# A change to a kernel

A Trainium2 kernel in raw Bass. Each change is traced through the code before it is run; then its result is given, and at the end why.

## The inputs

From the reference program:

~~~python
kernel_name = 'mk_macaron_d2_jaxref_r8_4ea749'
~~~

The reference program's inputs, by name, type and shape:

~~~text
L0_attn_x: float32 [8, 256, 128]
L0_attn_time_decay: float32 [128]
L0_attn_time_first: float32 [128]
L0_attn_W_tm: float32 [128, 384]
L0_attn_g1: float32 [128]
L0_attn_b1: float32 [128]
L0_attn_tmk: float32 [1, 1, 128]
L0_attn_tmv: float32 [1, 1, 128]
L0_attn_tmr: float32 [1, 1, 128]
L0_attn_W_cm: float32 [128, 512]
L0_attn_W_cp: float32 [512, 128]
L0_attn_g2: float32 [128]
L0_attn_b2: float32 [128]
L0_attn_cmk: float32 [1, 1, 128]
L0_attn_cmr: float32 [1, 1, 128]
L0_ffn_w_router: float32 [128, 8]
L0_ffn_fc1_w: float32 [8, 128, 256]
L0_ffn_fc2_w: float32 [8, 128, 128]
L0_ffn_gate_w: float32 [128, 256]
L0_ffn_up_w: float32 [128, 256]
L0_ffn_down_w: float32 [256, 128]
L1_attn_W_in: float32 [256, 128]
L1_attn_W_dt: float32 [16, 128]
L1_attn_b_dt: float32 [16]
L1_attn_W_B: float32 [1024, 128]
L1_attn_W_C: float32 [1024, 128]
L1_attn_W_out: float32 [128, 128]
L1_attn_A_log: float32 [16]
L1_ffn_w12: float32 [8, 256, 128]
L1_ffn_w3: float32 [8, 128, 128]
L1_ffn_shared_w1: float32 [512, 128]
L1_ffn_shared_w2: float32 [512, 128]
L1_ffn_shared_w3: float32 [128, 512]
L1_ffn_router_w: float32 [8, 128]
L1_ffn_expert_bias: float32 [8]
~~~

## The kernel

This version passes the check below. Parts that the changes do not touch are left out, as marked.

~~~python
from contextlib import ExitStack
import concourse.bass as bass
# ... lines 3 to 8 stand in the diff
U32 = mybir.dt.uint32
P = 128
BATCH, SEQ = 8, 256
TOKENS = BATCH * SEQ
TILES = TOKENS // P
BT = 4
BLK = BT * P
NBLK = TILES // BT
# ... lines 17 to 19 left out
class Count:
    def __init__(self, sem):
        self.sem = sem
        self.base = 0
    def at(self, value):
        least = value if isinstance(value, int) else value.min_val
        assert least + self.base > 0
        return value + self.base
class FfnWeights:
    def __init__(self, sb, tag, shared):
        self.shared = shared
        self.units = shared + EXPERTS
        self.up = [sb(f"{tag}_up{s}", [P, self.units, 2, P], F32R) for s in ("hi", "lo")]
        self.down = [sb(f"{tag}_down{s}", [P, self.units, P], F32R) for s in ("hi", "lo")]
        self.router = [sb(f"{tag}_router{s}", [P, EXPERTS], F32R) for s in ("hi", "lo")]
# ... lines 35 to 44 left out
        for (shape, parts, hi, lo), raw, (count, total) in zip(self.jobs, self.raws, self.arrived):
# ... lines 46 to 51 left out
def split_hi(nc, act, c, job):
    (shape, parts, hi, lo), raw, (count, total) = job
    act.wait_ge(count.sem, count.at(total))
    nc.scalar.copy(hi, raw).then_inc(c["raw_hi"].sem, 1)
def split_lo(nc, dve, c, job, k):
    (shape, parts, hi, lo), raw, arrived = job
    dve.wait_ge(c["raw_hi"].sem, c["raw_hi"].at(k + 1))
    nc.vector.tensor_tensor(lo, raw, hi.bitcast(F32), ALU.subtract).then_inc(c["raw_lo"].sem, 1)
def three_pass(pe, out, weights, moving, start, stop):
    pe.matmul(out, weights[0], moving[0], start=start, stop=False)
    pe.matmul(out, weights[0], moving[1], start=False, stop=False)
    return pe.matmul(out, weights[1], moving[0], start=False, stop=stop)
class Start:
    def __init__(self, nc, c, norm, x, xt, ident, half):
        self.nc, self.c, self.norm, self.x, self.xt, self.ident, self.half = (
            nc, c, norm, x, xt, ident, half)
# ... lines 68 to 76 left out
    def scale(self, pool):
        c, norm = self.c, self.norm
        pool.wait_ge(c["moments"].sem, c["moments"].at(NBLK + 1))
        self.nc.gpsimd.tensor_scalar(norm["veps"][:], norm["moments"][:, :, 1], LN_EPS, None, ALU.add).then_inc(c["veps"].sem, 1)
        pool.wait_ge(c["veps"].sem, c["veps"].at(NBLK + 1))
        self.nc.gpsimd.tensor_tensor(norm["rstd"][:], norm["veps"][:], self.half[:, 0:BT], ALU.pow).then_inc(c["rstd"].sem, 1)
# ... lines 83 to 95 left out
    def high(self, act, bank):
        c = self.c
        act.wait_ge(c["xt"].sem, c["xt"].at(NBLK + 1))
        self.nc.scalar.copy(self.xt[0][:, 0:BLK], bank).then_inc(c["xhi"].sem, 1)
    def low(self, dve, bank):
        c = self.c
        dve.wait_ge(c["xhi"].sem, c["xhi"].at(NBLK + 1))
        self.nc.vector.tensor_tensor(self.xt[1][:, 0:BLK], bank, self.xt[0][:, 0:BLK].bitcast(F32),
                                     ALU.subtract).then_inc(c["xlo"].sem, 1)
def ffn_phase(nc, tag, counts, spare, sb, ps, x, xt, consts, w, softmax, expert_bias, gate_dram, norm,
# ... lines 106 to 121 left out
    with ExitStack() as ctx:
# ... lines 123 to 157 left out
        def _(pe):
            def up(n, u):
# ... lines 160 to 164 left out
                three_pass(pe, ps_a[:, u % 2], [t[:, u, 0] for t in w.up], xs, True, True).then_inc(c["a"].sem, 1)
                pe.wait_ge(c["p1"].sem, c["p1"].at(g - 1))
                three_pass(pe, ps_b[:, u % 2], [t[:, u, 1] for t in w.up], xs, True, True).then_inc(c["b"].sem, 1)
# ... lines 168 to 174 left out
            def head(n, step):
# ... lines 176 to 181 left out
                if step == 1:
# ... lines 183 to 185 left out
                    three_pass(pe, ps_l[0:EXPERTS, :], [t[:] for t in w.router], xs, True, True).then_inc(c["lg"].sem, 1)
                if step == 2:
                    pe.wait_ge(c["lgs"].sem, c["lgs"].at(n + 1))
                    pe.sem_inc(spare["pe"], 1)
# ... lines 190 to 196 left out
                                 consts["ident"][:]).then_inc(c["gt"].sem, 1)
# ... lines 198 to 266 left out
                    act.wait_ge(c["gt"].sem, c["gt"].at(n + 1))
# ... lines 268 to 483 left out
        def _(sp):
            def rows(n):
# ... lines 486 to 517 left out
def rwkv_phase(nc, counts, spare, sb, ps, x, xt, consts, w, v):
# ... lines 519 to 525 left out
    with ExitStack() as ctx:
        def tiles(name, shape, dt=F32):
            return [ctx.enter_context(sb(f"rw_{name}{h}", shape, dt)) for h in range(2)]
# ... lines 529 to 547 left out
        ba, bv, bc = ([ctx.enter_context(ps(f"rw_{n}{h}", [P, BLK], F32)) for h in range(2)] for n in ("ba", "bv", "bc"))
# ... lines 549 to 551 left out
        ident = consts["ident"]
# ... lines 553 to 707 left out
        def _(dve):
# ... lines 709 to 729 left out
            def mix(name, h, i):
                m = i * 2 + h
                q, bank, xp, dst = {"k": (0, ba, xpk, key), "v": (1, bv, xpv, val), "r": (2, bc, xpr, rg)}[name]
# ... lines 733 to 777 left out
            def blend2(h, m):
                dve.wait_ge(c["r_q2"].sem, c["r_q2"].at(m + 1))
                V.scalar_tensor_tensor(out=t2[h][:], in0=t1[h][:], scalar=0.5, in1=val[h][:],
                                       op0=ALU.mult, op1=ALU.add).then_inc(c["r_y"].sem, 1)
            def receptance(h, m):
                dve.wait_ge(c["r_y"].sem, c["r_y"].at(m + 1))
                dve.wait_ge(c["r_tr"].sem, c["r_tr"].at(m + 1))
                V.scalar_tensor_tensor(out=t1[h][:], in0=rg[h][:], scalar=1.0, in1=t2[h][:],
                                       op0=ALU.add, op1=ALU.mult).then_inc(c["r_ry"].sem, 1)
            def add_x(h, m):
                dve.wait_ge(c["r_ry"].sem, c["r_ry"].at(m + 1))
                V.scalar_tensor_tensor(out=mid(x2[h]), in0=t1[h][:], scalar=0.5, in1=mid(y0[h]),
                                       op0=ALU.mult, op1=ALU.add).then_inc(c["r_x2"].sem, 1)
            def wrap_x(h, m):
                dve.wait_ge(c["r_x2"].sem, c["r_x2"].at(m + 1))
                V.tensor_copy(x2[h][:, :, 0:1], x2[h][:, :, SEQ:T1]).then_inc(c["r_x2w"].sem, 1)
            def ln2_stats(h, m):
# ... lines 795 to 799 left out
                dve.sem_inc(spare["dve"], 1)
# ... lines 801 to 809 left out
            def low2(h, m):
                dve.wait_ge(c["r_zh2"].sem, c["r_zh2"].at(m + 1))
                V.tensor_tensor(blk(xt[1], m), zf[h][:], blk(xt[0], m).bitcast(F32), ALU.subtract).then_inc(c["r_zl2"].sem, 1)
                dve.wait_ge(c["r_xp2"].sem, c["r_xp2"].at(m + 1))
                V.scalar_tensor_tensor(out=xpr[h][:], in0=zf[h][:], scalar=v["cmr"], in1=xpr[h][:],
                                       op0=ALU.mult, op1=ALU.add).then_inc(c["r_rr"].sem, 1)
            def channel(i):
                for j in range(4):
                    for h in range(2):
# ... lines 819 to 821 left out
                        V.scalar_tensor_tensor(out=xpv[h][:], in0=(ba[h], bv[h])[j % 2][:], scalar=v["cmk"], in1=xpk[h][:],
                                               op0=ALU.mult, op1=ALU.add).then_inc(c["r_kx"].sem, 1)
# ... lines 824 to 830 left out
                for h in range(2):
                    dve.wait_ge(c["r_sh"].sem, c["r_sh"].at(slot(i, 3, h)))
                    V.tensor_tensor(slo[h][:, 1], sqs[h][1], shi[h][:, 1].bitcast(F32), ALU.subtract).then_inc(c["r_sl"].sem, 1)
            def gated(h, m):
                dve.wait_ge(c["r_vv"].sem, c["r_vv"].at((m - h) * 4 + (7 + h)))
                dve.wait_ge(c["r_tr2"].sem, c["r_tr2"].at(m + 1))
                V.scalar_tensor_tensor(out=t1[h][:], in0=rg[h][:], scalar=1.0, in1=seqs(bc[h]),
                                       op0=ALU.add, op1=ALU.mult).then_inc(c["r_g"].sem, 1)
                dve.wait_ge(c["r_g"].sem, c["r_g"].at(m + 1))
                V.scalar_tensor_tensor(out=t4[h][:], in0=t1[h][:], scalar=0.5, in1=mid(x2[h]),
                                       op0=ALU.mult, op1=ALU.add).then_inc(c["r_o"].sem, 1)
            def add_out(h, m):
                dve.wait_ge(c["r_ot"].sem, c["r_ot"].at(m + 1))
                xb = x[:, bass.ts(m, BT)]
                V.tensor_tensor(xb, tok((b1, b2)[h]), xb, ALU.add).then_inc(c["r_out"].sem, 1)
# ... lines 846 to 906 left out
        def _(pool):
            G = nc.gpsimd
            half = consts["minus_half"]
            def ln_scale(n):
                some = slice(n * BT, n * BT + BT)
                r, var, half = rs1[:, :, some], mom1[:, some, 1], consts["minus_half"][:, some]
                if n == 0:
                    pool.wait_ge(c["r_mom"].sem, c["r_mom"].at(1))
                pool.sem_inc(spare["pool"], 1)
                G.tensor_scalar(r[:, 0], var, LN_EPS, None, ALU.add).then_inc(c["r_c1"].sem, 1)
                pool.wait_ge(c["r_c1"].sem, c["r_c1"].at(3 * n + 1))
                G.tensor_tensor(r[:, 1], r[:, 0], half, ALU.pow)
                G.tensor_scalar(r[:, 2], r[:, 0], LN_EPS, None, ALU.mult).then_inc(c["r_c1"].sem, 1)
                pool.wait_ge(c["r_c1"].sem, c["r_c1"].at(3 * n + 2))
                G.tensor_tensor(r[:, 3], r[:, 2], var, ALU.add).then_inc(c["r_c1"].sem, 1)
                pool.wait_ge(c["r_c1"].sem, c["r_c1"].at(3 * n + 3))
                G.tensor_tensor(r[:, 4], r[:, 3], half, ALU.pow).then_inc(c["r_rs"].sem, 1)
            def below_max(h, m):
                pool.wait_ge(c["r_M"].sem, c["r_M"].at(m + 1))
                G.tensor_tensor(t2[h][:], key[h][:], mid(mx[h]), ALU.subtract).then_inc(c["r_dk"].sem, 1)
            def below_peak(h, m):
                pool.wait_ge(c["r_pm"].sem, c["r_pm"].at(m + 1))
                G.tensor_tensor(t2[h][:], key[h][:], t4[h][:], ALU.subtract).then_inc(c["r_a2"].sem, 1)
            def bonus(h, m):
                pool.wait_ge(c["r_bb"].sem, c["r_bb"].at(m + 1))
                G.tensor_tensor(t3[h][:], prev(bb[h]), key[h][:], ALU.subtract).then_inc(c["r_du"].sem, 1)
            def ln2_scale(h, m):
                r = rs[h]
                pool.wait_ge(c["r_mom2"].sem, c["r_mom2"].at(m + 1))
                pool.sem_inc(spare["pool"], 1)
                G.tensor_scalar(r[:, 0], mom[h][:, :, 1], LN_EPS, None, ALU.add).then_inc(c["r_c2"].sem, 1)
                pool.wait_ge(c["r_c2"].sem, c["r_c2"].at(m + 1))
                G.tensor_tensor(r[:, 1], r[:, 0], half[:, 0:BT], ALU.pow).then_inc(c["r_rs2"].sem, 1)
            def square_lo(i):
                for j in range(3):
                    for h in range(2):
                        pool.wait_ge(c["r_sh"].sem, c["r_sh"].at(slot(i, j, h)))
                        G.tensor_tensor(slo[h][:, j % 2], sqs[h][j % 2], shi[h][:, j % 2].bitcast(F32),
                                        ALU.subtract).then_inc(c["r_sl"].sem, 1)
# ... lines 946 to 959 left out
    for name in RWKV_SEMS:
        if name in once:
            c[name].base += once[name]
        else:
            c[name].base += per.get(name, 1) * NBLK
RWKV_SEMS = ("r_st r_mom r_rs r_tok r_tt r_y0 r_zf r_zh r_zl r_xp r_kvr r_k r_v r_r r_M r_dm r_dk r_d r_B r_ln r_bb r_pm "
             "r_a1 r_a2 r_e r_ev r_aa r_du r_tr r_th r_q r_q2 r_y r_ry r_x2 r_x2w r_t2 r_st2 r_mom2 r_rs2 r_tok2 r_t3 "
# ... lines 967 to 982 stand in the diff
        def tiles(name, shape, dt=F32):
            return [one(f"{name}{h}", shape, dt) for h in range(2)]
        u, xraw, zs = keep["u"], keep["xraw"], keep["zs"]
        stats, mom = one("stats", [P, TILES, 6]), one("mom", [P, TILES, 2])
        rs = one("rs", [P, 2, TILES])
        na = one("na", [P, TILES, HEADS])
        dt, dA = u, na
        dAp = [one("dA" + p, [P, TILES, HEADS], F32R) for p in ("hi", "lo")]
# ... lines 991 to 1002 stand in the diff
        ps_y = ctx.enter_context(ps("mb_y", [P, 4, P], F32))
        ps_t = (ps_d[0], ps_d[1], ps_yt, ps_y)
        ps_in = [ps_c[k].rearrange("p (t f) s -> p t (f s)", t=2) for k in range(2)]
        xn = sm[0]
        ps_sum = ps_y[:, 0:2].rearrange("p t (m h) -> p t m h", h=HEADS)
# ... lines 1008 to 1013 stand in the diff
            return t.rearrange("p (r j d) -> p r j d", j=4, d=HEAD_DIM)
        def turned(t):
            return t.rearrange("p (j r d) -> p r j d", j=4, d=HEAD_DIM)
        def spread(t):
# ... lines 1018 to 1025 stand in the diff
        def _(pe):
            def piece(h, m, k, bank):
                for j in range(4):
                    last = three_pass(pe, bank[:, j], [t[:, PIECES[k], bass.ts(j, P)] for t in w["bc"]],
# ... lines 1030 to 1067 stand in the diff
                pe.wait_ge(c["m_yc"].sem, c["m_yc"].at(m + 1))
                pe.wait_ge(c["m_out"].sem, c["m_out"].at(m))
                pe.wait_ge(c["m_ee"].sem, c["m_ee"].at(1))
                for part in range(3):
                    last = pe.transpose(ps_y[:, part], yt[:, part], ident[:])
                last.then_inc(c["m_sel"].sem, 1)
            def turn_y(h, m):
                pe.wait_ge(c["m_yt"].sem, c["m_yt"].at(m + 1))
                for t in range(2):
                    last = pe.transpose(ps_y[:, t], ytok[:, t], ident[:])
                last.then_inc(c["m_yT"].sem, 1)
            def project_out(h, m):
                pe.wait_ge(c["m_yl"].sem, c["m_yl"].at(m + 1))
                for t in range(2):
                    last = three_pass(pe, ps_y[:, 2 + t], [q[:, bass.ts(t, P)] for q in yT], [q[:] for q in w["out"]],
                                      True, True)
                last.then_inc(c["m_ow"].sem, 1)
            def section(h, m, first=False, more=True):
                for q in range(GROUPS):
                    decay(h, m, q)
                    products(h, m, q, 0, more)
                    if q == 1 and not first:
                        to_tokens(1 - h, m - 1)
                    if q:
                        outputs(h, m, q - 1)
                    elif not first:
                        outputs(1 - h, m - 1, GROUPS - 1)
                    products(h, m, q, 1, more)
# ... lines 1096 to 1102 stand in the diff
            def turn(n):
                pe.wait_ge(c["m_tok"].sem, c["m_tok"].at(n + 1))
                for t in range(BT):
                    last = pe.transpose(ps_t[n][:, t], xn[n % 2][:, t], ident[:])
                last.then_inc(c["m_t"].sem, 1)
            def project(k):
                if k % 2 == 0:
                    pe.wait_ge(c["m_xl"].sem, c["m_xl"].at(k // 2 + 1))
                if k >= 2:
                    pe.wait_ge(c["m_zs"].sem, c["m_zs"].at(k - 1))
                for t in range(2):
                    last = three_pass(pe, ps_in[k % 2][:, t, 0:2 * P + HEADS], [q[:, bass.ts(2 * k + t, P)] for q in xt],
                                      [q[:] for q in w["in"]], True, True)
                last.then_inc(c["m_pj"].sem, 1)
            for name, k in credit.items():
                pe.sem_inc(c[name].sem, k)
# ... lines 1119 to 1127 left out
            for k in range(4, 8):
                project(k)
            pe.wait_ge(c["raw_lo"].sem, c["raw_lo"].at(5))
            for k in range(4):
# ... lines 1132 to 1138 stand in the diff
                for k in range(2):
# ... lines 1140 to 1145 stand in the diff
                section(0, i * 2 + 2)
            section(1, BATCH - 1, more=False)
            outputs(1, BATCH - 1, GROUPS - 1)
            to_tokens(1, BATCH - 1)
            turn_y(1, BATCH - 1)
            project_out(1, BATCH - 1)
        @block.scalar
        def _(act):
# ... lines 1154 to 1160 stand in the diff
            def take_y(h, m):
                act.wait_ge(c["m_yT"].sem, c["m_yT"].at(m + 1))
                nc.scalar.copy(yT[0][:], ps_turn).then_inc(c["m_yh"].sem, 1)
            def section(h, m, first=False, more=True):
                for q in range(GROUPS):
                    for t in range(2):
                        g = m * 8 + (2 * q + t)
                        act.wait_ge(c["m_D"].sem, c["m_D"].at(g + 1))
                        if q >= 2 or not first:
                            act.wait_ge(c["m_Y"].sem, c["m_Y"].at(m * 4 + (q - 1)))
                        A(sm[q % 2][t][:], ps_d[t][:], ACT.Exp).then_inc(c["m_E"].sem, 1)
                        if t == 0:
                            act.wait_ge(c["m_CB"].sem, c["m_CB"].at(g + 1))
                            nc.scalar.copy(off[q % 2][:], half(q, 0, more)[:, :, P:SEQ]).then_inc(c["m_off"].sem, 1)
                    if q == 0 and not first:
                        take_yt(1 - h, m - 1)
                    if q == 3 and not first:
                        take_y(1 - h, m - 1)
                    if more:
                        take_bc(1 - h, m + 1, q, half(q, 2))
            def take_x(n):
                act.wait_ge(c["m_t"].sem, c["m_t"].at(n + 1))
                nc.scalar.copy(xt[0][:, bass.ts(n, BLK)], ps_t[n][:].rearrange("p j c -> p (j c)")).then_inc(c["m_xh"].sem, 1)
            def take_in(k):
                act.wait_ge(c["m_pj"].sem, c["m_pj"].at(k + 1))
                tiles2 = slice(2 * k, 2 * k + 2)
                nc.scalar.copy(xraw[:, tiles2], ps_in[k % 2][:, :, 0:P])
                nc.scalar.copy(u[:, tiles2], ps_in[k % 2][:, :, 2 * P:2 * P + HEADS])
                A(zs[:, tiles2], ps_in[k % 2][:, :, P:2 * P], ACT.Silu).then_inc(c["m_zs"].sem, 1)
# ... lines 1190 to 1204 left out
            take_bc(0, 0, 0, ps_c[0])
            act.wait_ge(c["m_na"].sem, c["m_na"].at(1))
            A(na[:], na[:], ACT.Exp).then_inc(c["m_ex"].sem, 1)
            take_bc(0, 0, 1, ps_c[1])
            act.wait_ge(c["m_ex"].sem, c["m_ex"].at(2))
# ... lines 1210 to 1217 stand in the diff
                section(0, i * 2 + 2)
            section(1, BATCH - 1, more=False)
            take_yt(1, BATCH - 1)
            take_y(1, BATCH - 1)
# ... lines 1222 to 1240 stand in the diff
                dve.wait_ge(c["m_CB"].sem, c["m_CB"].at(g + 1))
                if t == 0:
                    dve.wait_ge(c["m_off"].sem, c["m_off"].at(m * 4 + (q + 1)))
                V.tensor_tensor(sm[q % 2][t][:], sm[q % 2][t][:], half(q, t, more)[:, :, 0:P], ALU.mult).then_inc(c["m_read"].sem, 1)
            def gated(h, m):
                dve.wait_ge(c["m_sel"].sem, c["m_sel"].at(m + 1))
                V.tensor_tensor(by_head(yo[:]), turned(ps_y[:, 2]), spread(ee[:, 1, m]), ALU.mult).then_inc(c["m_yo"].sem, 1)
                V.tensor_tensor(by_head(ytok[:, 0]), turned(ps_y[:, 0]), by_head(zs[:, m * 2]), ALU.mult)
                dve.wait_ge(c["m_yo"].sem, c["m_yo"].at(m + 1))
                V.tensor_tensor(by_head(yo[:]), turned(ps_y[:, 1]), by_head(yo[:]), ALU.add).then_inc(c["m_yb"].sem, 1)
                dve.wait_ge(c["m_yb"].sem, c["m_yb"].at(m + 1))
                V.tensor_tensor(ytok[:, 1], yo[:], zs[:, m * 2 + 1], ALU.mult).then_inc(c["m_yt"].sem, 1)
            def low_y(h, m):
                dve.wait_ge(c["m_yh"].sem, c["m_yh"].at(m + 1))
                V.tensor_tensor(yT[1][:], ps_turn, yT[0][:].bitcast(F32), ALU.subtract).then_inc(c["m_yl"].sem, 1)
            def add_out(h, m):
                dve.wait_ge(c["m_ow"].sem, c["m_ow"].at(m + 1))
                xb = x[:, bass.ts(m, 2)]
                V.tensor_tensor(xb, ps_y[:, 2:4], xb, ALU.add).then_inc(c["m_out"].sem, 1)
# ... lines 1260 to 1276 stand in the diff
                for j in range(n * BT, n * BT + BT):
                    last = V.bn_stats(stats[:, j], x[:, j])
                last.then_inc(c["m_st"].sem, 1)
                dve.wait_ge(c["m_st"].sem, c["m_st"].at(n + 1))
                for j in range(n * BT, n * BT + BT):
                    last = V.bn_aggr(mom[:, j], stats[:, j])
                last.then_inc(c["m_mom"].sem, 1)
            def normed(n):
                dve.wait_ge(c["m_rs"].sem, c["m_rs"].at(n + 1))
                if n >= 2:
                    dve.wait_ge(c["m_t"].sem, c["m_t"].at(n - 1))
                for j in range(BT):
                    t = n * BT + j
                    last = V.tensor_scalar(xn[n % 2][:, j], x[:, t], mom[:, t, 0:1], rs[:, 1, t:t + 1], ALU.subtract, ALU.mult)
                last.then_inc(c["m_tok"].sem, 1)
            def low_x(n):
                dve.wait_ge(c["m_xh"].sem, c["m_xh"].at(n + 1))
# ... lines 1294 to 1299 stand in the diff
            norm(1)
            normed(0)
            split_lo(nc, dve, c, jobs[3], 3)
            normed(1)
# ... lines 1304 to 1307 left out
            normed(2)
            norm(3)
            low_x(2)
            normed(3)
# ... lines 1312 to 1317 stand in the diff
            dve.wait_ge(c["m_zs"].sem, c["m_zs"].at(8))
# ... lines 1319 to 1326 stand in the diff
            V.tensor_tensor(dA[:], dt[:], v["neg_a"][:].unsqueeze(1).broadcast_to([P, TILES, HEADS]), ALU.mult).then_inc(c["m_dA"].sem, 1)
            dve.wait_ge(c["m_dA"].sem, c["m_dA"].at(1))
# ... lines 1329 to 1337 stand in the diff
                section(0, i * 2 + 2)
            section(1, BATCH - 1, more=False)
            gated(1, BATCH - 1)
            low_y(1, BATCH - 1)
            add_out(1, BATCH - 1)
        @block.gpsimd
        def _(pool):
            G = nc.gpsimd
            def inputs(h, m, used):
                if used:
                    pool.wait_ge(c["m_Y"].sem, c["m_Y"].at(m * 4 - 4))
                for t in range(2):
                    xin = xraw[:, m * 2 + t].rearrange("p (h d) -> p h d", d=HEAD_DIM)
                    for r in range(GROUPS):
                        s = slice(4 * r, 4 * r + 4)
                        last = G.tensor_tensor(columns(xp[h][:, t], r), xin[:, s],
                                               dt[:, m * 2 + t, s].unsqueeze(2).broadcast_to([P, 4, HEAD_DIM]), ALU.mult)
                last.then_inc(c["m_xp"].sem, 1)
                pool.wait_ge(c["m_xp"].sem, c["m_xp"].at(m + 1))
                for r in range(GROUPS):
# ... lines 1358 to 1384 stand in the diff
                some = slice(n * BT, n * BT + BT)
                pool.wait_ge(c["m_mom"].sem, c["m_mom"].at(n + 1))
                G.tensor_scalar(rs[:, 0, some], mom[:, some, 1], LN_EPS, None, ALU.add).then_inc(c["m_c"].sem, 1)
                pool.wait_ge(c["m_c"].sem, c["m_c"].at(n + 1))
                G.tensor_tensor(rs[:, 1, some], rs[:, 0, some], consts["minus_half"][:, some], ALU.pow).then_inc(c["m_rs"].sem, 1)
            G.memset(consts["gt_f"][:], 1.0)
            G.memset(consts["le_f"][:], 1.0).then_inc(c["filled"].sem, 1)
# ... lines 1392 to 1394 left out
            G.affine_select(out=consts["gt_f"][:], in_=consts["gt_f"][:], compare_op=ALU.is_gt, fill=0.0, base=0,
                            pattern=[[-1, P]], channel_multiplier=1)
            G.affine_select(out=consts["le_f"][:], in_=consts["le_f"][:], compare_op=ALU.is_ge, fill=0.0, base=0,
                            pattern=[[1, P]], channel_multiplier=-1).then_inc(c["filled"].sem, 1)
            scale(2)
            scale(3)
            for h in range(2):
                G.memset(xp[h][:], 0.0)
# ... lines 1403 to 1423 stand in the diff
def program(nc, a, out):
    with ExitStack() as ctx:
        def sb(name, shape, dt):
            return ctx.enter_context(nc.sbuf_tensor(name, shape, dt))
        def sem(name):
            return ctx.enter_context(nc.semaphore(name))
        x = sb("x", [P, TILES, P], F32)
        xt = [sb(f"xt_{s}", [P, TOKENS], F32R) for s in ("hi", "lo")]
        consts = {
            "ident": sb("ident", [P, P], F32),
            "iota8": sb("iota8", [P, BT, EXPERTS], F32),
            "minus_half": sb("minus_half", [P, TILES], F32),
        }
        bias = sb("bias", [P, EXPERTS], F32)
        norm = {"stats": sb("norm_stats", [P, BT, 6], F32), "moments": sb("norm_moments", [P, BT, 2], F32),
                "veps": sb("norm_veps", [P, BT], F32), "rstd": sb("norm_rstd", [P, BT], F32),
                "xn": sb("norm_xn", [P, BT, P], F32)}
        names = ("a b sil p1 hhi hlo prod row0 row1 row2 row3 store stored down route xn xt xhi xlo lg lgs lgt gth gates gt gts acc_s ot out "
# ... lines 1442 to 1448 stand in the diff
        x_dram = a["L0_attn_x"].rearrange("b (h p) c -> p (b h) c", p=P)
        out_dram = out.rearrange("b (h p) c -> p (b h) c", p=P)
        def ffn_jobs(w, gate, up, down, e_up, e_down, router):
# ... lines 1452 to 1454 left out
            for h in range(2):
                s = slice(S + 4 * h, S + 4 * h + 4)
# ... lines 1457 to 1465 left out
        def owned(scope):
            return lambda name, shape, dt: scope.enter_context(nc.sbuf_tensor(name, shape, dt))
# ... lines 1468 to 1477 left out
        kept = {"xraw": sb("mb_xraw", [P, TILES, P], F32)}
# ... lines 1479 to 1509 left out
        def setup():
            with ExitStack() as scope:
                w0_set = RawWeights(owned(scope), counts, "w0", w0_jobs(), one_semaphore=False)
                block = scope.enter_context(nc.Block())
                @block.gpsimd
                def _(pool):
                    nc.gpsimd.memset(consts["ident"][:], 0.0).then_inc(counts["filled"].sem, 1)
# ... lines 1517 to 1519 left out
                    pool.wait_ge(counts["filled"].sem, counts["filled"].at(1))
                    nc.gpsimd.affine_select(out=consts["ident"][:], in_=consts["ident"][:],
                                            compare_op=ALU.not_equal, fill=1.0, base=0, pattern=[[-1, P]],
                                            channel_multiplier=1)
                @block.sync
                def _(sp):
                    sp.dma_start(x[:], x_dram).then_inc(counts["io"].sem, 16)
                    w0_set.load(sp)
                    sp.dma_start(bias[:], a["L1_ffn_expert_bias"].rearrange("(a e) -> a e", a=1).broadcast_to(
                        [P, EXPERTS])).then_inc(counts["io"].sem, 16)
# ... lines 1530 to 1532 left out
                    sp.wait_ge(counts["io"].sem, counts["io"].at(32))
# ... lines 1534 to 1560 left out
        def mamba_stage():
            with ExitStack() as scope:
# ... lines 1563 to 1567 left out
                mv = dict(mb_vec, neg_a=keep("mb_nega", [P, HEADS], F32))
# ... lines 1569 to 1601 left out
        if STAGES[-1][:3] != "ffn":
            with nc.Block() as block:
                @block.sync
                def _(sp):
                    sp.dma_start(out_dram, x[:]).then_inc(counts["io"].sem, 16)
                    sp.wait_ge(counts["io"].sem, counts["io"].at(16))
# ... lines 1608 to 1633 left out
~~~

## The check

Each version is built for the chip and then run in the instruction-level simulator with its race detector on. The run must end, and the outputs must be finite and agree with the reference within bounds. A version can fail by a data race, a semaphore race, a deadlock, NaN or inf, wrong values, a read of memory that it has not written, or a refusal by the build. The simulator fills memory that was never written with NaN and refuses most reads of bytes that still belong to an earlier tile. The race detector takes semaphore waits and drains, with what follows from them, as order. Queue order serves between TensorE's matmuls and transposes, except in the row-tile case below; on another engine it does not order a compute instruction's write after an earlier compute instruction's read, whatever the distance. It also counts as data races, when nothing orders them, two engines on one PSUM bank and 32-partition quadrant, reads included; two matmuls from different row tiles of one tiling mode into one bank and quadrant; and two Pool instructions in which different Q7 cores both read or both write the same 16 partitions, the cores being counted from each operand's start partition. A wait on an engine's compute instruction covers its earlier compute instructions. Most reads of SBUF or PSUM bytes last written under another tensor's name are refused, padding included.

## Change 1, to the kernel above

~~~diff
--- before.py
+++ after.py
@@ -3,6 +3,7 @@
 from concourse import mybir
 ALU = mybir.AluOpType
 ACT = mybir.ActivationFunctionType
+AX = mybir.AxisListType
 F32 = mybir.dt.float32
 F32R = mybir.dt.float32r
 BF16 = mybir.dt.bfloat16
@@ -967,16 +968,17 @@
              "r_zf2 r_zh2 r_zl2 r_xp2 r_rr r_tr2 r_kk r_kx r_sq r_sh r_sl r_vv r_g r_o r_ot r_out r_c1 r_c2 r_pad").split()
 HEADS, STATE, HEAD_DIM = 16, 64, 8
 MAMBA_SEMS = ("m_st m_mom m_c m_rs m_tok m_t m_xh m_xl m_pj m_u m_na m_ex m_ln m_dt m_dA m_dh m_dl m_zs m_sum m_ee "
-              "m_bc m_bh m_rh m_rl m_D m_E m_CB m_off m_read m_sm m_xp m_xd m_Y m_yc m_sel m_yo m_yb m_yt m_yT m_yh m_yl m_ow "
+              "m_bc m_bh m_mask m_grid m_cut m_rest m_wide m_C m_H m_T m_mv m_D m_E m_CB m_off m_read m_xp m_xd m_Y m_yc m_sel m_yo m_yb m_yt m_yT m_yh m_yl m_ow "
               "m_out").split()
+SPENT = RWKV_SEMS[:len(MAMBA_SEMS)]
 def mamba_phase(nc, counts, spare, sb, ps, x, xt, consts, w, v, keep, mb):
     c = counts
     credit = {"m_out": 1, "m_E": 2, "m_yc": 1}
+    GRID, FLOOR, LATER = 24576.0, -128.0, -32768.0
     for name, k in credit.items():
         c[name].base += k
     GROUPS = HEADS // 4
     PIECES = (0, 2, 1, 3)
-    USES = 3 * GROUPS
     with ExitStack() as ctx:
         def one(name, shape, dt=F32):
             return ctx.enter_context(sb(f"mb_{name}", shape, dt))
@@ -991,12 +993,23 @@
         ee = one("ee", [P, 2, BATCH, HEADS])
         xp, xd = tiles("xp", [P, 2, HEADS, 32]), tiles("xd", [P, HEADS, 32])
         yo, ytok = one("yo", [P, P]), one("ytok", [P, 2, P])
-        bc = [tiles("bc" + p, [P, 4, 4, SEQ], F32R) for p in ("hi", "lo")]
+        bc = tiles("bc", [P, 4, 4, SEQ])
         yt = one("yt", [P, 3, P])
         yT = [one("yT" + p, [P, SEQ], F32R) for p in ("hi", "lo")]
-        rh, rl = tiles("rh", [P, 4, P], F32R), tiles("rl", [P, 4, P], F32R)
+        mv = [tiles(f"mv{t}", [P, 4, P], F32R) for t in range(2)]
+        rows = tiles("rows", [P, 2, P], F32R)
+        odd, even, minus_odd, minus_low = (one(n, [P, 1]) for n in ("odd", "even", "minus_odd", "minus_low"))
+        own = one("own", [P, 4])
+        ident_b, later_b = one("ident_b", [P, P], BF16), one("later_b", [P, 4, P], BF16)
+        grid = one("grid", [P, TILES * HEADS])
+        cut = one("cut", [P, 2, TILES * HEADS])
+        cut_p = [one("cut" + p, [P, 2, TILES * HEADS], F32R) for p in ("hi", "lo")]
+        wide = [one("wide" + p, [P, TILES, P], F32R) for p in ("hi", "lo")]
+        off = tiles("off", [P, 4, P])
+        first = [t[:].rearrange("p k l -> p (k l)").bitcast(F32R) for t in off]
+        parts = tiles("parts", [P, BLK], F32R)
+        ends, starts = wide
         sm = [tiles(f"sm{q}", [P, 4, P]) for q in range(2)]
-        off = tiles("off", [P, 4, P])
         ps_d = [ctx.enter_context(ps(f"mb_d{t}", [P, 4, P], F32)) for t in range(2)]
         ps_c = [ctx.enter_context(ps(f"mb_c{t}", [P, 4, SEQ], F32)) for t in range(2)]
         ps_yt = ctx.enter_context(ps("mb_pyt", [P, 4, P], F32))
@@ -1008,6 +1021,8 @@
         ps_turn = ps_y[:, 0:2].rearrange("p t c -> p (t c)")
         block = ctx.enter_context(nc.Block())
         ident = consts["ident"]
+        def m_positive(m):
+            return not isinstance(m, int) or m > 0
         def head_of(q, k):
             return 4 * q + 2 * (k % 2) + k // 2
         def by_head(t):
@@ -1018,8 +1033,10 @@
             return t.rearrange("p (r j) -> p r j", j=4).unsqueeze(3).broadcast_to([P, GROUPS, 4, HEAD_DIM])
         def columns(t, r):
             return t[:, 4 * r:4 * r + 4, HEAD_DIM * r:HEAD_DIM * r + HEAD_DIM]
-        def use(m, q, j, more=True):
-            return m * USES + (4 + (3 if more else 2) * q + j)
+        def spread_rows(t, kind):
+            return t[:].rearrange("p t (q r k) -> p (t q) r k", q=GROUPS, r=8)[:, :, 4 * kind:4 * kind + 4]
+        def compact(t, kind):
+            return t[:, kind].rearrange("p (g k) -> p g k", k=4).unsqueeze(2).broadcast_to([P, TILES * GROUPS, 4, 4])
         def half(q, j, more=True):
             return ps_c[((3 if more else 2) * q + j) % 2]
         @block.tensor
@@ -1030,38 +1047,56 @@
                                       [q[:, bass.ts(m, SEQ)] for q in xt], True, True)
                 last.then_inc(c["m_bc"].sem, 1)
             def decay(h, m, q):
+                if q == 0:
+                    pe.wait_ge(c["m_mv"].sem, c["m_mv"].at(m + 1))
+                band = slice(32 * q, 32 * q + 32)
                 for t in range(2):
-                    g = m * 8 + (2 * q + t)
-                    pe.wait_ge(c["m_rl"].sem, c["m_rl"].at(g + 1))
-                    pe.wait_ge(c["m_rh"].sem, c["m_rh"].at(g + 1))
-                    pe.wait_ge(c["m_E"].sem, c["m_E"].at(g - 1))
-                    out = ps_d[t][:].rearrange("p h l -> p (h l)")
-                    pe.matmul(out, consts["gt"][:], rh[t][:].rearrange("p h l -> p (h l)"), start=True, stop=False)
-                    pe.matmul(out, consts["gt"][:], rl[t][:].rearrange("p h l -> p (h l)"), start=False,
-                              stop=True).then_inc(c["m_D"].sem, 1)
+                    pe.wait_ge(c["m_E"].sem, c["m_E"].at(m * 8 + (2 * q + t - 1)))
+                    pe.matmul(ps_d[t][:].rearrange("p h l -> p (h l)"), ident_b[:], later_b[:].rearrange("p h l -> p (h l)"),
+                              start=True, stop=False)
+                for t in range(2):
+                    pe.matmul(ps_d[t][:].rearrange("p h l -> p (h l)"), rows[h][band, t],
+                              mv[t][h][band].rearrange("p h l -> p (h l)"), start=False, stop=True).then_inc(c["m_D"].sem, 1)
+            def bank_free(m, q, j, more):
+                if j == 0 and q == 0:
+                    pe.wait_ge(c["m_bh"].sem, c["m_bh"].at(m * 4 + 4))
+                    if m_positive(m):
+                        pe.wait_ge(c["m_read"].sem, c["m_read"].at(m * 8))
+                elif j == 0:
+                    pe.wait_ge(c["m_read"].sem, c["m_read"].at(m * 8 + (2 * q if more else 2 * q - 1)))
+                elif j == 1 and (more or q == 0):
+                    pe.wait_ge(c["m_bh"].sem, c["m_bh"].at(m * 4 + (4 + q)))
+                elif j == 1:
+                    pe.wait_ge(c["m_read"].sem, c["m_read"].at(m * 8 + 2 * q))
+                else:
+                    pe.wait_ge(c["m_read"].sem, c["m_read"].at(m * 8 + (2 * q + 1)))
             def products(h, m, q, t, more):
-                pe.wait_ge(c["m_read"].sem, c["m_read"].at(use(m, q, t, more) - 1))
+                bank_free(m, q, t, more)
                 for k in (0, 2, 1, 3):
                     hd = head_of(q, k)
-                    rows = slice(STATE * (hd % 2), STATE * (hd % 2) + STATE)
+                    state = slice(STATE * (hd % 2), STATE * (hd % 2) + STATE)
                     r, j = hd // 2 // 4, hd // 2 % 4
-                    B = [p[h][rows, r, j, bass.ts(t, P)] for p in bc]
-                    C = [p[h][rows, 2 + r, j, t * P:SEQ] for p in bc]
-                    last = three_pass(pe, half(q, t, more)[:, k, 0:SEQ - t * P], B, C, True, True)
+                    last = pe.matmul(half(q, t, more)[:, k, 0:SEQ - t * P], bc[h][state, r, j, bass.ts(t, P)],
+                                     bc[h][state, 2 + r, j, t * P:SEQ], start=True, stop=True)
                 last.then_inc(c["m_CB"].sem, 1)
+            def cumulate(g, bank):
+                for t in range(BT):
+                    for k in range(2):
+                        last = pe.matmul(bank[:, t], wide[k][:, g * BT + t], consts["le"][:], start=k == 0, stop=k == 1)
+                last.then_inc(c["m_C"].sem, 1)
             def outputs(h, m, q):
                 if q == 0:
                     pe.wait_ge(c["m_xd"].sem, c["m_xd"].at(m + 1))
                     pe.wait_ge(c["m_yc"].sem, c["m_yc"].at(m))
-                pe.wait_ge(c["m_sm"].sem, c["m_sm"].at(m * 8 + (2 * q + 2)))
+                pe.wait_ge(c["m_read"].sem, c["m_read"].at(m * 8 + (2 * q + 2)))
                 pe.wait_ge(c["m_off"].sem, c["m_off"].at(m * 4 + (q + 1)))
                 for part in range(3):
                     for k in range(4):
                         hd = head_of(q, k)
                         lhs = xd[h][:, hd] if part == 2 else xp[h][:, part, hd]
                         rhs = off[q % 2][:, k] if part == 2 else sm[q % 2][part][:, k]
-                        rows = slice(32 * (hd % 4), 32 * (hd % 4) + 32)
-                        last = pe.matmul(ps_yt[rows, part], lhs, rhs, start=q == 0 and part == 0,
+                        quarter = slice(32 * (hd % 4), 32 * (hd % 4) + 32)
+                        last = pe.matmul(ps_yt[quarter, part], lhs, rhs, start=q == 0 and part == 0,
                                          stop=q == GROUPS - 1 and part == 2)
                 last.then_inc(c["m_Y"].sem, 1)
             def to_tokens(h, m):
@@ -1096,7 +1131,7 @@
                     if q == 3 and not first:
                         turn_y(1 - h, m - 1)
                     if more:
-                        pe.wait_ge(c["m_read"].sem, c["m_read"].at(use(m, q, 2) - 1))
+                        bank_free(m, q, 2, more)
                         piece(1 - h, m + 1, q, half(q, 2))
                 if not first:
                     project_out(1 - h, m - 1)
@@ -1132,7 +1167,7 @@
                 if k < 2:
                     pe.wait_ge(c["m_zs"].sem, c["m_zs"].at(7 + k))
                 else:
-                    pe.wait_ge(c["m_read"].sem, c["m_read"].at(k - 1))
+                    pe.wait_ge(c["m_bh"].sem, c["m_bh"].at(k - 1))
                 piece(0, 0, k, ps_c[k % 2])
             pe.wait_ge(c["m_dl"].sem, c["m_dl"].at(1))
             for t, tri in ((0, "gt"), (1, "le")):
@@ -1140,6 +1175,12 @@
                     part = dAp[k][:].rearrange("p (m t) h -> p t m h", t=2)[:, t]
                     last = pe.matmul(ps_sum[:, t], consts[tri][:], part, start=k == 0, stop=k == 1)
             last.then_inc(c["m_sum"].sem, 1)
+            pe.wait_ge(c["m_wide"].sem, c["m_wide"].at(4))
+            for g, bank in enumerate((ps_d[0], ps_d[1], ps_yt)):
+                cumulate(g, bank)
+            pe.wait_ge(c["m_T"].sem, c["m_T"].at(1))
+            cumulate(3, ps_d[0])
+            pe.wait_ge(c["m_T"].sem, c["m_T"].at(4))
             section(0, 0, first=True)
             with pe.Fori(0, BATCH // 2 - 1) as i:
                 section(1, i * 2 + 1)
@@ -1154,7 +1195,7 @@
             A = nc.scalar.activation
             def take_bc(h, m, k, bank):
                 act.wait_ge(c["m_bc"].sem, c["m_bc"].at(m * 4 + (k + 1)))
-                nc.scalar.copy(bc[0][h][:, PIECES[k]], bank[:]).then_inc(c["m_bh"].sem, 1)
+                nc.scalar.copy(bc[h][:, PIECES[k]], bank[:]).then_inc(c["m_bh"].sem, 1)
             def take_yt(h, m):
                 act.wait_ge(c["m_Y"].sem, c["m_Y"].at(m * 4 + 4))
                 nc.scalar.copy(yt[:], ps_yt[:, 0:3]).then_inc(c["m_yc"].sem, 1)
@@ -1210,8 +1251,16 @@
             A(na[:], na[:], ACT.Ln, bias=1.0).then_inc(c["m_ln"].sem, 1)
             take_bc(0, 0, 2, ps_c[0])
             take_bc(0, 0, 3, ps_c[1])
+            act.wait_ge(c["m_cut"].sem, c["m_cut"].at(1))
+            for kind in range(2):
+                nc.scalar.copy(spread_rows(wide[0], kind), compact(cut_p[0], kind)).then_inc(c["m_wide"].sem, 1)
             act.wait_ge(c["m_sum"].sem, c["m_sum"].at(1))
             A(ee[:], ps_sum, ACT.Exp).then_inc(c["m_ee"].sem, 1)
+            for g, bank in enumerate((ps_d[0], ps_d[1], ps_yt, ps_d[0])):
+                act.wait_ge(c["m_C"].sem, c["m_C"].at(g + 1))
+                if g >= 2:
+                    act.wait_ge(c["m_T"].sem, c["m_T"].at(g - 1))
+                nc.scalar.copy(first[g % 2], bank[:].rearrange("p t l -> p (t l)")).then_inc(c["m_H"].sem, 1)
             section(0, 0, first=True)
             with act.Fori(0, BATCH // 2 - 1) as i:
                 section(1, i * 2 + 1)
@@ -1222,19 +1271,41 @@
         @block.vector
         def _(dve):
             V = nc.vector
-            def low_bc(h, m, k, bank):
-                dve.wait_ge(c["m_bh"].sem, c["m_bh"].at(m * 4 + (k + 1)))
-                V.tensor_tensor(bc[1][h][:, PIECES[k]], bank[:], bc[0][h][:, PIECES[k]].bitcast(F32),
-                                ALU.subtract).then_inc(c["m_read"].sem, 1)
-            def right(m, q, t, first=False):
-                g = m * 8 + (2 * q + t)
-                if not first:
-                    dve.wait_ge(c["m_D"].sem, c["m_D"].at(g - 1))
-                for k in range(4):
-                    hd = head_of(q, k)
-                    last = V.tensor_scalar(rh[t][:, k], consts["le_f"][:], dAp[0][:, m * 2 + t, hd:hd + 1].bitcast(F32),
-                                           None, ALU.mult)
-                last.then_inc(c["m_rh"].sem, 1)
+            def row_masks():
+                kept = ident[:].rearrange("p (g o k) -> p o g k", o=2, k=4)
+                V.tensor_reduce(odd[:], kept[:, 1], AX.XY, ALU.add)
+                V.tensor_reduce(even[:], kept[:, 0], AX.XY, ALU.add)
+                V.tensor_reduce(minus_odd[:], kept[:, 1], AX.XY, ALU.add, negate=True)
+                V.tensor_reduce(minus_low[:], ident[:].rearrange("p (u v k) -> p v u k", v=2, k=8)[:, 1], AX.XY, ALU.add,
+                                negate=True)
+                V.tensor_reduce(own[:], ident[:].rearrange("p (g k) -> p k g", k=4), AX.X, ALU.add).then_inc(c["m_mask"].sem, 1)
+            def split_sums():
+                flat = dA[:].rearrange("p t h -> p (t h)")
+                dve.wait_ge(c["m_dA"].sem, c["m_dA"].at(1))
+                V.tensor_scalar(grid[:], flat, FLOOR, GRID, ALU.max, ALU.add).then_inc(c["m_grid"].sem, 1)
+                dve.wait_ge(c["m_grid"].sem, c["m_grid"].at(1))
+                V.tensor_scalar(cut[:, 0], grid[:], -GRID, None, ALU.add).then_inc(c["m_grid"].sem, 1)
+                dve.wait_ge(c["m_grid"].sem, c["m_grid"].at(2))
+                V.scalar_tensor_tensor(out=cut[:, 1], in0=flat, scalar=FLOOR, in1=cut[:, 0], op0=ALU.max,
+                                       op1=ALU.subtract).then_inc(c["m_grid"].sem, 1)
+                dve.wait_ge(c["m_grid"].sem, c["m_grid"].at(3))
+                V.tensor_copy(cut_p[0][:], cut[:]).then_inc(c["m_cut"].sem, 1)
+                dve.wait_ge(c["m_cut"].sem, c["m_cut"].at(1))
+                V.tensor_tensor(cut_p[1][:], cut[:], cut_p[0][:].bitcast(F32), ALU.subtract).then_inc(c["m_rest"].sem, 1)
+                dve.wait_ge(c["m_rest"].sem, c["m_rest"].at(1))
+                for kind in range(2):
+                    V.tensor_copy(spread_rows(wide[1], kind), compact(cut_p[1], kind)).then_inc(c["m_wide"].sem, 1)
+            def row_parts(g, bank):
+                dve.wait_ge(c["m_H"].sem, c["m_H"].at(g + 1))
+                dve.wait_ge(c["m_mask"].sem, c["m_mask"].at(1))
+                V.scalar_tensor_tensor(out=parts[g % 2][:], in0=first[g % 2].bitcast(F32), scalar=minus_low[:],
+                                       in1=bank[:].rearrange("p t l -> p (t l)"), op0=ALU.mult,
+                                       op1=ALU.add).then_inc(c["m_T"].sem, 1)
+                dve.wait_ge(c["m_T"].sem, c["m_T"].at(g + 1))
+                some = slice(g * BT, g * BT + BT)
+                of = parts[g % 2][:].bitcast(F32).rearrange("p (t l) -> p t l", t=BT)
+                V.tensor_scalar(ends[:, some], of, even[:], odd[:], ALU.mult, ALU.add)
+                V.tensor_scalar(starts[:, some], of, minus_odd[:], even[:], ALU.mult, ALU.add).then_inc(c["m_grid"].sem, 1)
             def decayed(m, q, t, more):
                 g = m * 8 + (2 * q + t)
                 dve.wait_ge(c["m_E"].sem, c["m_E"].at(g + 1))
@@ -1260,17 +1331,11 @@
             def section(h, m, first=False, more=True):
                 for q in range(GROUPS):
                     for t in range(2):
-                        if q + 1 < GROUPS:
-                            right(m, q + 1, t)
-                        elif more:
-                            right(m + 1, 0, t)
                         decayed(m, q, t, more)
                     if q == 2 and not first:
                         gated(1 - h, m - 1)
                     if q == 3 and not first:
                         low_y(1 - h, m - 1)
-                    if more:
-                        low_bc(1 - h, m + 1, q, half(q, 2))
                 if not first:
                     add_out(1 - h, m - 1)
             def norm(n):
@@ -1294,6 +1359,7 @@
                 V.tensor_tensor(xt[1][:, bass.ts(n, BLK)], ps_t[n][:].rearrange("p j c -> p (j c)"),
                                 xt[0][:, bass.ts(n, BLK)].bitcast(F32), ALU.subtract).then_inc(c["m_xl"].sem, 1)
             jobs = split_jobs([mb])
+            row_masks()
             norm(0)
             for k in range(3):
                 split_lo(nc, dve, c, jobs[k], k)
@@ -1312,6 +1378,9 @@
             dve.wait_ge(c["filled"].sem, c["filled"].at(2))
             V.tensor_copy(consts["gt"][:], consts["gt_f"][:])
             V.tensor_copy(consts["le"][:], consts["le_f"][:])
+            V.tensor_copy(ident_b[:], ident[:])
+            for k in range(4):
+                V.tensor_scalar(later_b[:, k], consts["le_f"][:], -LATER, LATER, ALU.mult, ALU.add)
             low_x(3)
             dve.wait_ge(c["m_ex"].sem, c["m_ex"].at(1))
             V.tensor_scalar(v["neg_a"][:], v["neg_a"][:], -1.0, None, ALU.mult)
@@ -1319,8 +1388,6 @@
             V.tensor_tensor(u[:], u[:], v["b_dt"][:].unsqueeze(1).broadcast_to([P, TILES, HEADS]), ALU.add).then_inc(c["m_u"].sem, 1)
             dve.wait_ge(c["m_u"].sem, c["m_u"].at(1))
             V.scalar_tensor_tensor(out=na[:], in0=u[:], scalar=-1.0, in1=u[:], op0=ALU.mult, op1=ALU.min).then_inc(c["m_na"].sem, 1)
-            for k in range(2):
-                low_bc(0, 0, k, ps_c[k])
             dve.wait_ge(c["m_ln"].sem, c["m_ln"].at(1))
             V.scalar_tensor_tensor(out=dt[:], in0=u[:], scalar=0.0, in1=na[:], op0=ALU.max, op1=ALU.add).then_inc(c["m_dt"].sem, 1)
             dve.wait_ge(c["m_dt"].sem, c["m_dt"].at(1))
@@ -1329,9 +1396,9 @@
             V.tensor_copy(dAp[0][:], dA[:]).then_inc(c["m_dh"].sem, 1)
             dve.wait_ge(c["m_dh"].sem, c["m_dh"].at(1))
             V.tensor_tensor(dAp[1][:], dA[:], dAp[0][:].bitcast(F32), ALU.subtract).then_inc(c["m_dl"].sem, 1)
-            for t in range(2):
-                right(0, 0, t, first=True)
-                low_bc(0, 0, 2 + t, ps_c[t])
+            split_sums()
+            for g, bank in enumerate((ps_d[0], ps_d[1], ps_yt, ps_d[0])):
+                row_parts(g, bank)
             section(0, 0, first=True)
             with dve.Fori(0, BATCH // 2 - 1) as i:
                 section(1, i * 2 + 1)
@@ -1358,27 +1425,19 @@
                     last = G.tensor_tensor(columns(xd[h], r), columns(xp[h][:, 0], r),
                                            ee[:, 0, m, 4 * r:4 * r + 4].unsqueeze(2).broadcast_to([P, 4, HEAD_DIM]), ALU.mult)
                 last.then_inc(c["m_xd"].sem, 1)
-            def right(m, q, t, first=False):
-                if not first:
-                    pool.wait_ge(c["m_D"].sem, c["m_D"].at(m * 8 + (2 * q + t - 1)))
-                part = dAp[1][:, m * 2 + t, 4 * q:4 * q + 4].bitcast(F32).rearrange("p (b a) -> p a b", a=2)
-                G.tensor_tensor(rl[t][:].rearrange("p (a b) l -> p a b l", a=2),
-                                consts["le_f"][:].unsqueeze(1).unsqueeze(1).broadcast_to([P, 2, 2, P]),
-                                part.unsqueeze(3).broadcast_to([P, 2, 2, P]), ALU.mult).then_inc(c["m_rl"].sem, 1)
-            def causal(m, q, t, more):
-                pool.wait_ge(c["m_read"].sem, c["m_read"].at(use(m, q, t, more) + 1))
-                pool.sem_inc(spare["pool"], 1)
-                tile = sm[q % 2][t]
-                G.affine_select(out=tile[:], in_=tile[:], compare_op=ALU.is_ge, fill=0.0, base=0,
-                                pattern=[[0, 4], [1, P]], channel_multiplier=-1).then_inc(c["m_sm"].sem, 1)
+            def ranges(h, m):
+                if m_positive(m) and not (isinstance(m, int) and m < 2):
+                    pool.wait_ge(c["m_D"].sem, c["m_D"].at(m * 8 - 8))
+                col = own[:].rearrange("p (b a) -> p a b", a=2).unsqueeze(3).broadcast_to([P, 2, 2, P])
+                for t in range(2):
+                    G.tensor_tensor(mv[t][h][:].rearrange("p (a b) l -> p a b l", a=2),
+                                    ends[:, m * 2 + t].bitcast(F32).unsqueeze(1).unsqueeze(1).broadcast_to([P, 2, 2, P]),
+                                    col, ALU.mult)
+                G.tensor_copy(rows[h][:], starts[:, bass.ds(m * 2, 2)]).then_inc(c["m_mv"].sem, 1)
             def section(h, m, first=False, more=True):
                 for q in range(GROUPS):
-                    for t in range(2):
-                        if q + 1 < GROUPS:
-                            right(m, q + 1, t)
-                        elif more:
-                            right(m + 1, 0, t)
-                        causal(m, q, t, more)
+                    if q == 1 and more:
+                        ranges(1 - h, m + 1)
                     if q == 2 and more:
                         inputs(1 - h, m + 1, not first)
             def scale(n):
@@ -1403,21 +1462,22 @@
                 last = G.memset(xd[h][:], 0.0)
             last.then_inc(c["filled"].sem, 1)
             pool.wait_ge(c["filled"].sem, c["filled"].at(3))
-            pool.wait_ge(c["m_dl"].sem, c["m_dl"].at(1))
-            for t in range(2):
-                right(0, 0, t, first=True)
+            pool.wait_ge(c["m_grid"].sem, c["m_grid"].at(4))
+            ranges(0, 0)
             pool.wait_ge(c["m_ee"].sem, c["m_ee"].at(1))
             inputs(0, 0, False)
+            pool.wait_ge(c["m_grid"].sem, c["m_grid"].at(7))
             section(0, 0, first=True)
             with pool.Fori(0, BATCH // 2 - 1) as i:
                 section(1, i * 2 + 1)
                 section(0, i * 2 + 2)
             section(1, BATCH - 1, more=False)
-    for name, k in {"m_st": 4, "m_mom": 4, "m_c": 4, "m_rs": 4, "m_tok": 4, "m_t": 4, "m_xh": 4, "m_xl": 4, "m_pj": 8, "m_zs": 8,
+    for name, k in {"m_mask": 1, "m_grid": 7, "m_cut": 1, "m_rest": 1, "m_wide": 4, "m_C": 4, "m_H": 4, "m_T": 4,
+                    "m_st": 4, "m_mom": 4, "m_c": 4, "m_rs": 4, "m_tok": 4, "m_t": 4, "m_xh": 4, "m_xl": 4, "m_pj": 8, "m_zs": 8,
                     "m_u": 1, "m_na": 1, "m_ex": 2, "m_ln": 1, "m_dt": 1, "m_dA": 1, "m_dh": 1, "m_dl": 1, "m_sum": 1, "m_ee": 1,
                     "filled": 3, "raw_hi": 5, "raw_lo": 5}.items():
         c[name].base += k
-    for name, k in {"m_bc": 4, "m_bh": 4, "m_rh": 8, "m_rl": 8, "m_D": 8, "m_E": 8, "m_CB": 8, "m_off": 4, "m_read": USES, "m_sm": 8,
+    for name, k in {"m_bc": 4, "m_bh": 4, "m_mv": 1, "m_D": 8, "m_E": 8, "m_CB": 8, "m_off": 4, "m_read": 8,
                     "m_xp": 1, "m_xd": 1, "m_Y": 4, "m_yc": 1, "m_sel": 1, "m_yo": 1, "m_yb": 1, "m_yt": 1, "m_yT": 1,
                     "m_yh": 1, "m_yl": 1, "m_ow": 1, "m_out": 1}.items():
         c[name].base += k * BATCH
@@ -1442,7 +1502,7 @@
                  "stats moments veps rstd score gap filled io raw0 raw1 raw2 raw3 raw4 raw5 raw_hi raw_lo rw_raw w1_raw mb_raw").split()
         counts = {n: Count(sem("s_" + n)) for n in names}
         counts.update({n: Count(sem(n)) for n in RWKV_SEMS})
-        counts.update({n: Count(sem(n)) for n in MAMBA_SEMS})
+        counts.update({n: counts[spent] if spent else Count(sem(n)) for n, spent in zip(MAMBA_SEMS, SPENT)})
         spare = {n: sem("spare_" + n) for n in ("pe", "act", "dve", "pool")}
         w1 = FfnWeights(sb, "w1", 4)
         gate_dram = nc.dram_tensor("gate_rows", (NBLK * EXPERTS * BT, P), F32, kind="Internal").ap()
~~~

### Trace

1. Hunks in order:
- `AX` is imported.
- Semaphore names: `m_rh`, `m_rl`, `m_sm` go; `m_mask m_grid m_cut m_rest m_wide m_C m_H m_T m_mv` come. `SPENT` maps Mamba names onto RWKV `Count` objects.
- `bc` becomes one fp32 pair. New tiles: `mv`, `rows`, masks, `grid`, `cut`, `wide`, `parts`. `first` views `off`.
- `spread_rows` and `compact` replace `use`.
- PE: `decay` is an identity matmul plus a 32-row band matmul; `bank_free`, `cumulate` are new; products are one fp32 matmul.
- ACT: the `wide` copies and four `first` copies.
- DVE: `row_masks`, `split_sums`, `row_parts`; `low_bc` and `right` go.
- Pool: `ranges` replaces `right` and `causal`.
- Totals: `m_read` is 8 per batch.

2. Does the semaphore zip cover every name? `MAMBA_SEMS` has 20+28+1 = 49 names; `RWKV_SEMS` has 22+20+19 = 61. All 49 get a `Count`, the last being `r_kk`. The object is shared, so `base` continues across phases. That needs exact RWKV totals; `once` and `per` are left out, so only the printed addition `per.get(name, 1) * NBLK` can be followed. The printed single increments (`r_y`, `r_ry`, `r_x2`) agree with 4.

3. Space: removed are 32 KiB of `bc` lo and 8 KiB of `rh`/`rl`. Added are `wide` 16, `mv` 8, `parts` 4, `cut_p` 4, `cut` 2, `rows` 2, `grid` 1, `later_b` 1 KiB, plus about 0.3. The total falls.

4. Is the arithmetic the old decay? `wide` column 32q+4r+k holds head 4q+k, with r<4 the grid part and r>=4 the rest. `cumulate` gives running sums by row. `minus_low` is -1 for r in {2,3,6,7}, so `parts` holds hi in one pair and bank minus hi in the other. `ends = of*even + odd`, `starts = of*minus_odd + even`. The band product is the sum of hi and lo of cum(l) - cum(s), selected by `own`. `own` column 2b+a at slot 2a+b equals `head_of`. The old `gt` by `le` product summed s<j<=l, which is the same difference.

5. Does the mask replace `causal`? `later_b` is 0 for l>=s and -32768 elsewhere, both exact in bf16. The floor -128 bounds a tile sum at 16384, so a masked exponent is at most about -16384 and Exp gives 0. `GRID` 24576 has spacing 2^-9; 128 terms need 23 bits, which fit fp32. No NaN or large error arises here.

6. Are `ends`/`starts`, which alias `wide`, overwritten while PE still reads them? `row_parts(0)` writes tiles 0 to 3 after `m_H` 1, which follows `m_C` 1, raised by the last matmul of `cumulate(0)`. Each g reads only its own four tiles. Closed by `act.wait_ge(c["m_C"].sem, c["m_C"].at(g + 1))`.

7. `parts[0]` is rewritten by `row_parts(2)` after `row_parts(0)` read it on the same engine. The Trainium skill's Vector page warns that DVE order alone is not data safety. Between them DVE waits on `m_T.at(2)`, raised by an instruction behind those reads, so a completed wait covers them. The same holds for g=3 with `m_T.at(3)`.

8. `first` aliasing `off`: ACT at g=2 waits `m_T` 1 and at g=3 waits `m_T` 2, which are DVE's reads. The section's first `off[0]` write waits `m_D` and `m_CB`; PE enters the section only after `m_T` 4. PE refilling `ps_d[0]` in `cumulate(3, ps_d[0])` waits `m_T` 1, which follows both the ACT and the DVE read.

9. Counts. `m_wide`: two from ACT and two from DVE, with the only wait at the total 4. `m_grid`: 3, then one per `row_parts`, 7; Pool waits 4 for tiles 0 to 3, then 7. All increments are DVE's, hence no ambiguous wait.

10. `bank_free`, more=True, index 3q+j:
- q=1, j=0 (index 3): last used by index 1, `decayed(0,1)`, so `m_read` 8m+2; the code gives 2q = 2.
- q=1, j=1 (index 4): index 2, the piece, so `m_bh` 4m+5; the code gives 4+q = 5.
- j=2: index 3q, `decayed(q,0)`, 8m+2q+1, and that DVE read waits `m_off`.
- q=0: index 10 and piece 3 of the section before, `m_read` 8m and `m_bh` 4m+4.

For more=False at q=3, j=0 gives 2q-1 = 5 and j=1 gives 6, both right. For m=0 only `m_bh` 4 applies. `products` needs all four pieces of `bc[h]`: covered by the same 4m+4.

11. WAR of `bc[1-h]`: `take_bc` follows `m_bc` of batch m+1, behind PE's products of m-1. WAR of `mv`/`rows`: `ranges(h, m')` waits `m_D` 8m'-8, the last decay of m'-2; m'=1 is a first use. Loop values start at 8. `m_mv` totals 1+7 = 8.

12. `decay`: `m_E.at(8m+2q+t-1)` means the exponent of g-2, the bank's last user; m=0 draws on the credit of 2. The full 128-row matmul and the 32-row band write one bank. Is this a row-tile conflict? The check names different row tiles of one tiling mode; these are different modes, 128 rows against 32. Consecutive bands q and q+1 in one bank are separated by the `m_E` wait. Products at K=64 keep odd and even heads in separate banks (k 0,1 against 2,3).

13. Removing `m_sm`: `outputs` now waits `m_read` 8m+2q+2, DVE's write to `sm`. ACT rewrites `sm` after `m_Y`, as before.

14. Deadlock at start: ACT needs `m_cut`, which DVE gives without PE's `m_sum` or `m_C`; PE then gets `m_wide`; `m_C`, `m_H`, `m_T` run in a chain. Pool needs `m_grid` 4, then `m_ee`, which precedes ACT's `first` copies. In a section, `products(q,1)` needs `take_bc(q-1)`, already past in ACT's order. No cycle.

15. Legality: three free dims on `spread_rows` and on Pool's broadcasts; Pool touches SBUF only; bands start at 0, 32, 64, 96; each matmul writes 2 KiB or less in one bank.

16. No traced place leads to a failure. The riskiest new access is the band matmul on top of the identity matmul in one bank; the differing tiling modes and `m_E` close it. The shared RWKV counts remain less visible. The forecast is a pass.

Verdict before the run: it passes the check (chance of passing: 72 in 100).

### Result

The version passed the check. It also gave the right result on a Trainium2 chip.

## Why change 1 passed

A near version produced NaN or inf:

~~~text
NonfiniteError: dt.float32@mb_d0_set:[[512, 128], [1, 512]]_acted has 29270 nonfinite elements, 44.6624755859375%
~~~

From that version to this one (the hunks that bear on the fault; 3 others are left out):

~~~diff
--- before.py
+++ after.py
@@ -975,5 +975,5 @@
     c = counts
     credit = {"m_out": 1, "m_E": 2, "m_yc": 1}
-    GRID, FLOOR = 24576.0, -128.0
+    GRID, FLOOR, LATER = 24576.0, -128.0, -32768.0
     for name, k in credit.items():
         c[name].base += k
@@ -1001,4 +1001,5 @@
         odd, even, minus_odd, minus_low = (one(n, [P, 1]) for n in ("odd", "even", "minus_odd", "minus_low"))
         own = one("own", [P, 4])
+        ident_b, later_b = one("ident_b", [P, P], BF16), one("later_b", [P, 4, P], BF16)
         grid = one("grid", [P, TILES * HEADS])
         cut = one("cut", [P, 2, TILES * HEADS])
@@ -1052,6 +1053,9 @@
                 for t in range(2):
                     pe.wait_ge(c["m_E"].sem, c["m_E"].at(m * 8 + (2 * q + t - 1)))
+                    pe.matmul(ps_d[t][:].rearrange("p h l -> p (h l)"), ident_b[:], later_b[:].rearrange("p h l -> p (h l)"),
+                              start=True, stop=False)
+                for t in range(2):
                     pe.matmul(ps_d[t][:].rearrange("p h l -> p (h l)"), rows[h][band, t],
-                              mv[t][h][band].rearrange("p h l -> p (h l)"), start=True, stop=True).then_inc(c["m_D"].sem, 1)
+                              mv[t][h][band].rearrange("p h l -> p (h l)"), start=False, stop=True).then_inc(c["m_D"].sem, 1)
             def bank_free(m, q, j, more):
                 if j == 0 and q == 0:
@@ -1309,6 +1313,5 @@
                 if t == 0:
                     dve.wait_ge(c["m_off"].sem, c["m_off"].at(m * 4 + (q + 1)))
-                V.scalar_tensor_tensor(out=sm[q % 2][t][:], in0=sm[q % 2][t][:], scalar=1.0, in1=half(q, t, more)[:, :, 0:P],
-                                       op0=ALU.min, op1=ALU.mult).then_inc(c["m_read"].sem, 1)
+                V.tensor_tensor(sm[q % 2][t][:], sm[q % 2][t][:], half(q, t, more)[:, :, 0:P], ALU.mult).then_inc(c["m_read"].sem, 1)
             def gated(h, m):
                 dve.wait_ge(c["m_sel"].sem, c["m_sel"].at(m + 1))
@@ -1376,4 +1379,7 @@
             V.tensor_copy(consts["gt"][:], consts["gt_f"][:])
             V.tensor_copy(consts["le"][:], consts["le_f"][:])
+            V.tensor_copy(ident_b[:], ident[:])
+            for k in range(4):
+                V.tensor_scalar(later_b[:, k], consts["le_f"][:], -LATER, LATER, ALU.mult, ALU.add)
             low_x(3)
             dve.wait_ge(c["m_ex"].sem, c["m_ex"].at(1))
@@ -1429,14 +1435,6 @@
                                     col, ALU.mult)
                 G.tensor_copy(rows[h][:], starts[:, bass.ds(m * 2, 2)]).then_inc(c["m_mv"].sem, 1)
-            def causal(m, q, t, more):
-                pool.wait_ge(c["m_read"].sem, c["m_read"].at(m * 8 + (2 * q + t + 1)))
-                pool.sem_inc(spare["pool"], 1)
-                tile = sm[q % 2][t]
-                G.affine_select(out=tile[:], in_=tile[:], compare_op=ALU.is_ge, fill=0.0, base=0,
-                                pattern=[[0, 4], [1, P]], channel_multiplier=-1).then_inc(c["m_sm"].sem, 1)
             def section(h, m, first=False, more=True):
                 for q in range(GROUPS):
-                    for t in range(2):
-                        causal(m, q, t, more)
                     if q == 1 and more:
                         ranges(1 - h, m + 1)
~~~

The riskiest place is the exponential over the whole 128 by 128 square. For l<s, cum(l)-cum(s) is positive: `FLOOR` keeps each term at -128 or above, so it can reach about 16384, far beyond what fp32 Exp can hold. Before Exp, the changed `decay` puts `later_b` through an identity matmul with `start=True`, and the band product adds to it with `start=False`. `later_b` is 0 for l>=s and -32768 for l<s, so masked exponents stay at or below about -16384 and Exp gives 0.

The near version's band matmul had `start=True` and no mask. Its Exp wrote infinities, and only afterwards did `op0=ALU.min` and `affine_select` repair them. The message names the `mb_d0_set` values after activation: 29270 of 65536, or 44.66%. That is likely most of the 49.6% with l<s. The deciding rule is the check's: no NaN or inf on the way. On a chip, min and select would likely have hidden the infinities; not run.

The PSUM page supports the sum: the 128-row matmul with `first_mm` sets the bits in all four quadrants, so the band matmul accumulates. The wait on `m_E` keeps that matmul from overwriting a sum not yet read.

The trace in hindsight. Step 5 decided it: the bound 16384, less 32768, leaves at most -16384, so every masked Exp is 0; the near version's infinities are what the unmasked square gives. Step 12 closes the two matmuls in one bank, and step 13 the removal of `m_sm`. Step 2 rested partly on the left-out `once` and `per` values; the pass in the simulator, and the right result on the chip, settle that the shared counts add up and that the mixed tiling in one bank works in this kernel.

To carry over. When a causal mask moves across an exponential, bound the exponent on the masked side too: a later min or select does not satisfy a check that refuses infinities on the way.
